# A change to a kernel

A Trainium2 kernel in raw Bass. Each change is traced through the code before it is run; then its result is given, and at the end why.

## The inputs

The reference program's inputs, by name, type and shape:

~~~text
x: float32 [6250, 48]
src: int32 [200000]
dst: int32 [200000]
edge_attr_16: float32 [200000, 16]
edge_attr_40: float32 [200000, 40]
edge_weight: float32 [200000]
node_type_119: int32 [6250]
node_vec: float32 [6250]
L0_gnn_Wq: float32 [4, 48, 48]
L0_gnn_gq: float32 [4, 48]
L0_gnn_bq: float32 [4, 48]
L0_gnn_Wk: float32 [4, 48, 48]
L0_gnn_gk: float32 [4, 48]
L0_gnn_bk: float32 [4, 48]
L0_gnn_Wm: float32 [4, 48, 48]
L0_gnn_Wu: float32 [4, 96, 48]
L0_gnn_go: float32 [4, 48]
L0_gnn_bo: float32 [4, 48]
L0_gnn_F1W: float32 [40, 48]
L0_gnn_F1b: float32 [48]
L0_gnn_F2W: float32 [48, 48]
L0_gnn_F2b: float32 [48]
L0_gnn_gn: float32 [48]
L0_gnn_bn: float32 [48]
L0_gnn_emb: float32 [119, 32]
L0_gnn_adapt: float32 [32, 32]
L1_gnn_W1: float32 [112, 128]
L1_gnn_b1: float32 [128]
L1_gnn_W2: float32 [128, 128]
L1_gnn_b2: float32 [128]
L1_gnn_W3: float32 [128, 48]
L1_gnn_b3: float32 [48]
~~~

## The kernel

This version passes the check below. Parts that the changes do not touch are left out, as marked.

~~~python
from contextlib import ExitStack
import numpy as np
import concourse.bass as bass
from concourse import mybir
F32, I32, BF16 = mybir.dt.float32, mybir.dt.int32, mybir.dt.bfloat16
ALU = mybir.AluOpType
ACT = mybir.ActivationFunctionType
F8 = mybir.dt.float8e4
AX = mybir.AxisListType.X
P = 128
N = 6250
E = 200000
P = 128
N = 6250
E = 200000
NT = -(-N // P)
NP = NT * P
J = 1564
EP = P * J
SORT_J = 2048
# ... lines 21 to 27 left out
C = 34
CHUNKS = J // C
PAIRS = CHUNKS // 2
F = 48
RBF = 40
EF = 16
G = 32
HID = 128
# ... lines 36 to 45 left out
GR = 4
W = P * GR
# ... lines 48 to 55 left out
CHR = 2
HCH = 4
KROW = F + 4
EX = 6
# ... lines 60 to 71 left out
        self.eng, self.sem, self.n, self.base = eng, sem, 0, 0
    def step(self, ins):
        ins.then_inc(self.sem, 1)
        self.n += 1
# ... lines 76 to 80 left out
def column(ap):
    return ap.rearrange("(n a) -> n a", a=1)
class Bitonic:
    def __init__(self, nc, ident, buf, turned, s_ready, s_turned):
        self.nc, self.ident, self.buf, self.turned = nc, ident, buf, turned
# ... lines 86 to 143 left out
def sort_dst(nc, i, k):
    with ExitStack() as ctx:
        ph = Phase(nc, ctx, "sortdst")
        sb, sem = ph.sb, ph.sem
# ... lines 148 to 150 left out
        turned = ph.ps("turned", [P, SORT_J])
# ... lines 152 to 157 left out
        def _(pool):
            nc.gpsimd.iota(prow[:], [[0, 1]], base=0, channel_multiplier=1).then_inc(s_pos, 1)
# ... lines 160 to 166 left out
        def _(act):
# ... lines 168 to 171 left out
            act.dma_start(raw.bitcast(I32)[0:E, EF:], column(i["src"]), allow_slow_non_contiguous=True).then_inc(s_records, 16)
# ... lines 173 to 186 left out
def edge_keys(nc, i, k):
    rows_full, rest = E // J, E % J
    with ExitStack() as ctx:
        ph = Phase(nc, ctx, "keys")
        sb, sem = ph.sb, ph.sem
        both = sb("both", [P, 2, SORT_J], I32)
        ints = [both[:, o, 0:J] for o in range(2)]
        buf = [both[:, o, :].bitcast(F32) for o in range(2)]
        loc = [sb("sloc", [P, J]), sb("dloc", [P, J])]
        blk = [sb("sblk", [P, J]), sb("dblk", [P, J])]
# ... lines 197 to 220 left out
        attr = sb("attr", [P, C * RBF])
        zeros = sb("zeros", [P, C // 2 * F])
# ... lines 223 to 228 stand in the diff
             "s_pad", "s_in", "s_prev", "s_iota", "s_step", "s_gidx", "s_falls", "s_total", "s_key", "s_key0", "s_keyed", "s_spare", "s_sort", "s_zero",
             "s_out", "s_ready", "s_turned", "s_hist", "s_num", "s_flat", "s_mm", "s_mmc", "s_staged", "s_turn", "s_loc", "s_perm", "s_tail"))
        s_attr, s_inv, s_cnt = sem("s_attr"), sem("s_inv"), sem("s_cnt")
        s_lanes = [sem(f"s_lanes{b}") for b in range(2)]
        s_rows, s_put, s_stored, s_hot = ([sem(f"{n}{b}") for b in range(2)] for n in ("s_rows", "s_put", "s_stored", "s_hot"))
        hot = [[work[:, (b * 2 + o) * 850:(b * 2 + o) * 850 + C * NT // 2].bitcast(BF16).rearrange("p (c t) -> p c t", t=NT)
                for o in range(2)] for b in range(2)]
        HC = C // 2
        lane_hot = [both[:, b, 0:HC * P // 2].bitcast(BF16).rearrange("p (c l) -> p c l", l=P) for b in range(2)]
        block_hot = [both[:, b, HC * P // 2:HC * (P + NT) // 2 + 1].bitcast(BF16)[:, 0:HC * NT].rearrange("p (c t) -> p c t", t=NT) for b in range(2)]
        net = Bitonic(nc, k.ident, buf, turned, s_ready, s_turned)
# ... lines 240 to 243 left out
        def _(pool):
# ... lines 245 to 253 left out
            g.iota(gran[:], [[UT * P, 4], [1, P]], base=0, channel_multiplier=P, allow_small_or_imprecise_dtypes=True).then_inc(s_iota, 1)
# ... lines 255 to 293 left out
        def _(act):
# ... lines 295 to 300 left out
            def load(n):
                there = bass.ds(n * (C * RBF), C * RBF)
                act.dma_start(attr[0:112, :], attr_in[0:112, there]).then_inc(s_attr, 16)
                act.dma_start(attr[112:rows_full, :], attr_in[112:rows_full, there]).then_inc(s_attr, 16)
                act.dma_start(attr[rows_full:P, :], attr_tail[:, there]).then_inc(s_attr, 16)
            def fill(n, b, t):
                here = bass.ds(n * C, C)
# ... lines 308 to 311 left out
                nc.scalar.activation(rows[b][:, :, 0:RBF], attr[:].rearrange("p (c w) -> p c w", w=RBF), ACT.Copy).then_inc(s_put[b], 1)
# ... lines 313 to 330 left out
        def _(pe):
# ... lines 332 to 334 left out
            with pe.Fori(0, PAIRS) as n:
                for b in range(2):
                    pe.wait_ge(s_hot[b], n + 1)
# ... lines 338 to 341 left out
            t.transpose(small[0:NT, 0:NT], num[0][0:NT, :], k.ident[0:NT, 0:NT]).then_inc(s_mm, 1)
# ... lines 343 to 346 left out
            t.transpose(small[0:NT, 128:128 + NT], base[1][0:NT, 0:NT], k.ident[0:NT, 0:NT]).then_inc(s_mm, 1)
# ... lines 348 to 352 left out
            t.matmul(small[0:1, 448:448 + NT], final_b[0:NT, :], k.ident[0:NT, 0:NT], start=True, stop=True).then_inc(s_mm, 1)
# ... lines 354 to 369 left out
            t.transpose(small[0:NT, 128:128 + NT], base[0][0:NT, 0:NT], k.ident[0:NT, 0:NT]).then_inc(s_mm, 1)
# ... lines 371 to 378 left out
            with pe.Fori(0, CHUNKS) as n:
                for b in range(2):
                    pe.wait_ge(s_lanes[b], n + 1)
# ... lines 382 to 385 left out
        def _(dve):
# ... lines 387 to 401 left out
            v.memset(zeros[:], 0.0)
            v.memset(pad[:], 0.0)
# ... lines 404 to 409 stand in the diff
                ch.done(v.tensor_scalar(loc[o][:], kf[:], float(-(NT // 2)), 1.0 / NT, ALU.add, ALU.mult))
                ch.done(v.tensor_scalar(loc[o][:], loc[o][:], ROUND, -ROUND, ALU.add, ALU.add))
                ch.done(v.scalar_tensor_tensor(out=blk[o][:], in0=loc[o][:], scalar=float(-NT), in1=kf[:], op0=ALU.mult, op1=ALU.add))
# ... lines 413 to 416 left out
            ch.done(v.scalar_tensor_tensor(out=kf[:], in0=blk[0][:], scalar=float(KB), in1=blk[1][:], op0=ALU.mult, op1=ALU.add))
# ... lines 418 to 432 left out
            n0 = ch.n
            with dve.Fori(0, PAIRS) as t:
# ... lines 435 to 442 stand in the diff
            ch.n, ch.base = n0 + 2 * PAIRS, 0
            ch.done(v.tensor_scalar(num[0][0:1, 0:1], num[0][0:1, 0:1], float(E - EP), None, ALU.add))
# ... lines 445 to 542 left out
            for q in range(4):
# ... lines 544 to 546 left out
                for half in (slice(0, P // 2), slice(P // 2, P)):
                    ch.done(v.tensor_tensor(under, rows_of(level[0:UT, :], P // 2), bc(k.iota[0:UT, half], KB), ALU.is_le))
                    ch.done(v.tensor_tensor(under, under, rows_of(jump[0:UT, :], P // 2), ALU.mult))
# ... lines 550 to 554 left out
            ch.done(v.tensor_scalar(whole, wide[:, 0:NS], float(NS * P), None, ALU.min))
            ch.step(v.tensor_scalar(part, whole, P - 1, None, ALU.bitwise_and))
# ... lines 557 to 570 stand in the diff
            ch.n, ch.base = n0 + 2 * CHUNKS, 0
def bc(ap, n):
    return ap.unsqueeze(2).to_broadcast([ap.shape[0], ap.shape[1], n])
def rows_of(ap, n):
    return ap.unsqueeze(1).to_broadcast([ap.shape[0], n, ap.shape[1]])
# ... lines 576 to 580 left out
class Phase:
    def __init__(self, nc, ctx, tag):
        self.nc, self.ctx, self.tag, self.sems = nc, ctx, tag, []
    def sb(self, name, shape, dt=F32):
        return self.ctx.enter_context(self.nc.sbuf_tensor(f"{self.tag}_{name}", shape, dt))
    def ps(self, name, shape, dt=F32):
        return self.ctx.enter_context(self.nc.psum_tensor(f"{self.tag}_{name}", shape, dt))
    def sem(self, name):
        s = self.ctx.enter_context(self.nc.semaphore(f"{self.tag}_{name}"))
        self.sems.append(s)
        return s
# ... lines 592 to 627 left out
class Projector:
    def __init__(self, ph, ident):
        self.nc, self.ident = ph.nc, ident
# ... lines 631 to 633 left out
        self.s_t, self.s_tc, self.s_p, self.s_pc = (ph.sem(n) for n in ("s_turned", "s_turned_copied", "s_product", "s_product_copied"))
        self.npe = self.nact = self.ndve = 0
    def pe(self, pe, src, K, w, M):
        n0, groups = self.npe, NT // GRP
        for g in range(groups + 1):
            if g < groups:
                i = n0 + g
                if i >= 2:
                    pe.wait_ge(self.s_tc, i - 1)
# ... lines 643 to 645 left out
            if g >= 1:
                i = n0 + g - 1
                pe.wait_ge(self.s_tc, i + 1)
# ... lines 649 to 654 left out
    def act(self, act, K):
        for i in range(self.nact, self.nact + NT // GRP):
# ... lines 657 to 659 left out
            self.nc.scalar.activation(self.st[i % 2][0:K], self.pst[i % 2][0:K], ACT.Copy).then_inc(self.s_tc, 1)
# ... lines 661 to 685 left out
    def dve(self, dve, ch, x, out, gain=None, bias=None):
# ... lines 687 to 700 left out
def constants(nc, k):
    with ExitStack() as ctx:
        ph = Phase(nc, ctx, "const")
# ... lines 704 to 706 left out
        def _(pool):
            g = nc.gpsimd
            g.iota(k.iota[:], [[1, P]], base=0, channel_multiplier=0, allow_small_or_imprecise_dtypes=True)
            g.iota(k.rowstart[:], [[0, 1]], base=0, channel_multiplier=J, allow_small_or_imprecise_dtypes=True).then_inc(s_i, 1)
            g.memset(k.ones[:], 1.0)
            g.memset(k.ident[:], 0.0).then_inc(s, 1)
# ... lines 713 to 715 left out
            g.affine_select(out=k.ident[:], in_=k.ident[:], compare_op=ALU.not_equal, fill=1.0, base=0, pattern=[[-1, P]], channel_multiplier=1).then_inc(s_id, 1)
# ... lines 717 to 719 left out
        def _(dve):
            dve.wait_ge(s_id, 1)
            nc.vector.tensor_copy(k.identb[:], k.ident[:])
            nc.vector.tensor_scalar(k.far[:], k.ident[:], FAR_OFF, None, ALU.mult).then_inc(s_i, 1)
# ... lines 724 to 730 left out
        ins = nc.vector.tensor_tensor_scan(out[:, :, f], keep, val[:, :, f], before[:, f:f + 1], ALU.mult, ALU.add)
# ... lines 732 to 743 left out
def node_inputs(nc, k, i):
    with ExitStack() as ctx:
        ph = Phase(nc, ctx, "nodes")
        emb, embT, adapt = ph.sb("emb", [P, G]), ph.sb("embT", [G, P]), ph.sb("adapt", [G, G])
        both = ph.sb("both", [P, 2 * G])
# ... lines 749 to 754 left out
        ps = ph.ps("ps", [P, 512])
        s_in, s_zero, s_step, s_t, s_tc, s_m, s_both, s_z, s_tab, s_out, s_low, s_log = (
            ph.sem(n) for n in ("s_in", "s_zero", "s_step", "s_t", "s_tc", "s_m", "s_both", "s_z", "s_tab", "s_out", "s_low", "s_log"))
# ... lines 758 to 774 left out
        def _(pe):
            pe.wait_ge(s_in, NIN)
            nc.tensor.transpose(ps[0:G, 0:P], emb[:], k.ident[:]).then_inc(s_t, 1)
            pe.wait_ge(s_tc, 1)
            nc.tensor.matmul(ps[:, P:P + G], embT[:], adapt[:], start=True, stop=True).then_inc(s_m, 1)
# ... lines 780 to 791 left out
        def _(dve):
# ... lines 793 to 799 left out
            dve.sem_inc(s_tc, 1)
# ... lines 801 to 814 left out
def edge_pass(nc, k, i):
    COL = CHR * GR
    X, AD, MU, WT, SL, DL = RBF, RBF + F, RBF + F + G, RBF + TAB0, RBF + TAB0 + 1, RBF + TAB0 + 2
    CHN, TURN, RW = NS // CHR, 4, F + 2
    LOOPS = CHN // TURN
    with ExitStack() as ctx:
        ph = Phase(nc, ctx, "edges")
        two = range(2)
        perm_now = ph.sb("perm_now", [P, TURN, COL], I32)
        rows = [ph.sb(f"rows{b}", [P, COL, REC]) for b in range(TURN)]
        attr = [ph.sb(f"attr{b}", [P, CHR, GR * RBF]) for b in two]
        wt = [ph.sb(f"wt{b}", [P, COL]) for b in two]
        sl = [ph.sb(f"sl{b}", [P, CHR, GR], BF16) for b in two]
        row = [ph.sb(f"row{b}", [P, CHR, W], BF16) for b in two]
        oht = [ph.sb(f"oht{b}", [P, CHR, W // 2], BF16) for b in two]
        oht8 = [oht[b][:].bitcast(F8) for b in two]
        table = [ph.sb(f"table{b}", [P, CHR, 3, G], BF16) for b in two]
        lane = ph.sb("lane", [P, 1])
        hot_s = [ph.sb(f"hot_s{b}", [P, CHR, GR * P // 2], BF16) for b in two]
        hot_s8 = [hot_s[b][:].bitcast(F8).rearrange("p u (c l) -> p (u c) l", c=GR) for b in two]
        gate = [ph.sb(f"gate{b}", [P, COL, F]) for b in two]
        val, rest = ph.sb("val", [P, COL, RW]), ph.sb("rest", [P, COL, RW])
        val3 = [ph.sb(f"val3{b}", [P, COL, 3, RW], BF16) for b in two]
# ... lines 838 to 847 stand in the diff
        (s_w, s_ones, s_step, s_now, s_lane, s_attr, s_taken, s_seen, s_sl, s_slk, s_dl, s_table, s_t, s_tc, s_1, s_1a, s_2, s_2c, s_arg, s_cos,
         s_eq, s_exp, s_dot, s_val, s_seg, s_ev, s_row) = (ph.sem(n) for n in (
             "s_w", "s_ones", "s_step", "s_now", "s_lane", "s_attr", "s_taken", "s_seen", "s_sl", "s_slk", "s_dl", "s_table", "s_t", "s_tc", "s_1", "s_1a",
# ... lines 851 to 867 left out
        def _(pool):
            g = nc.gpsimd
            g.iota(lane[:], [[0, 1]], base=0, channel_multiplier=1, allow_small_or_imprecise_dtypes=True).then_inc(s_lane, 1)
            def step(n, s, t):
                p, b = s % 2, s
                if live(n, 0):
                    pool.wait_ge(s_now, n + 1)
                    after(pool, s_taken, n - 3)
                    after(pool, s_seen, n - 3)
                    pool.sem_inc(s_pool_turn, 1)
                    for c in range(COL):
                        gather(nc, rows[b][:, c, :], k.raw, perm_now[:, b, c:c + 1]).then_inc(s_rows[b], 16)
            steps(pool, step, 0)
# ... lines 881 to 890 stand in the diff
                    at = bass.ds(n * CHR, CHR)
                    sp.wait_ge(s_sl, n + 1)
                    sp.sem_inc(s_sp_turn, 1)
                    sp.dma_start(k.sloc_a.rearrange("u (p c) -> p u c", p=P)[:, at, :], sl[p][:]).then_inc(s_slk, 16)
                    sp.wait_ge(s_attr, n + 1)
                    sp.sem_inc(s_sp_turn, 1)
                    sp.dma_start(k.ea.rearrange("(p u) w -> p u w", p=P)[:, at, :], attr[p][:]).then_inc(s_kept[p], 16)
                    sp.dma_start(k.weights[:, bass.ds(n * COL, COL)], wt[p][:]).then_inc(s_kept[p], 16)
                    sp.wait_ge(s_slk, (n + 1) * 16)
                    sp.sem_inc(s_sp_turn, 1)
                    after(sp, s_eq, n - 1)
                    sp.sem_inc(s_sp_turn, 1)
                    sp.dma_start(row[p][:], k.sloc_a.rearrange("(a u) w -> a u w", a=1)[:, at, :].to_broadcast([P, CHR, W])).then_inc(s_row, 16)
                if live(n, 1):
                    sp.wait_ge(s_eq, n)
                    sp.sem_inc(s_sp_turn, 1)
                    sp.dma_start(k.oht_s.rearrange("(p u) w -> p u w", p=P)[:, bass.ds((n - 1) * CHR, CHR), :], oht[1 - p][:]).then_inc(s_ohk[1 - p], 16)
                if live(n, 2):
                    sp.wait_ge(s_val, n - 1)
                    sp.sem_inc(s_sp_turn, 1)
                    sp.dma_start(k.hot_s.rearrange("(p u) w -> p u w", p=P)[:, bass.ds((n - 2) * CHR, CHR), :], hot_s[p][:]).then_inc(s_hsk[p], 16)
# ... lines 912 to 917 left out
                sp.wait_ge(s_ohk[b], 16 * (CHN // 2))
                sp.wait_ge(s_hsk[b], 16 * (CHN // 2))
# ... lines 920 to 942 stand in the diff
                    after(pe, s_dot, n - 1)
                    pe.sem_inc(s_pe_turn, 1)
                    for u in range(CHR):
                        for c in range(GR):
                            for j in range(3):
                                ins = mm(ps_e[:, u, c * G:(c + 1) * G], oht8[1 - p][:, u, c::GR], table[1 - p][:, u, j, :], start=(j == 0), stop=(j == 2))
                    ins.then_inc(s_exp, 1)
# ... lines 950 to 958 stand in the diff
                    pe.sem_inc(s_pe_turn, 1)
                    for u in range(CHR):
                        for c in range(GR):
                            ins = mm(ps_s[:, u * (3 * RW):(u + 1) * (3 * RW)], hot_s8[p][:, u * GR + c, :], val3[p][:, u * GR + c].rearrange("p j w -> p (j w)"),
                                     start=(c == 0), stop=(c == GR - 1))
                    ins.then_inc(s_seg, 1)
            steps(pe, step, 2)
# ... lines 966 to 972 stand in the diff
                    act.wait_ge(s_dl, n)
                    act.sem_inc(s_taken, 1)
                    after(act, s_exp, n - 2)
                    for u in range(CHR):
                        block_i = act.value_load(k.irow[0:1, bass.ds((n - 1) * CHR + u, 1)], min_val=0, max_val=NT - 1)
# ... lines 978 to 984 stand in the diff
                if live(n, 0):
                    act.wait_ge(s_rows[b], (t + 1) * (16 * COL))
                    after(act, s_kept[p], halves(s, t) * 32)
                    after(act, s_t, n - 1)
                    a(wt[p][:], rows[b][:, :, WT], ACT.Copy)
                    a(attr[p][:].rearrange("p u (c w) -> p (u c) w", w=RBF), rows[b][:, :, 0:RBF], ACT.Copy).then_inc(s_attr, 1)
# ... lines 991 to 997 stand in the diff
            steps(act, step, 2)
        @block.vector
        def _(dve):
            v = nc.vector
            ch = Chain(dve, s_step)
# ... lines 1003 to 1008 stand in the diff
            def list_rows(n, b):
                v.tensor_copy(perm_now[:, b], k.perm[:, bass.ds(n * COL, COL)]).then_inc(s_now, 1)
            for b in range(3):
                list_rows(b, b)
            def step(n, s, t):
                p = s % 2
                st = n * CHR
                if live(n, 0):
                    list_rows(n + 3, (s + 3) % TURN)
                if live(n, 0):
                    r = rows[s]
                    dve.wait_ge(s_rows[s], (t + 1) * (16 * COL))
# ... lines 1021 to 1030 left out
                if live(n, 1):
# ... lines 1032 to 1035 left out
                    v.tensor_scalar(oht8[o], row[o][:], lane[:], None, ALU.is_equal, saturate=False).then_inc(s_eq, 1)
                if live(n, 3):
                    dve.wait_ge(s_seg, n - 2)
                    v.tensor_reduce(k.parts[:, bass.ds((n - 3) * (CHR * RW), CHR * RW)].rearrange("p (u w) -> p u w", u=CHR),
                                    ps_s[:, 0:CHR * 3 * RW].rearrange("p (u j w) -> p u w j", u=CHR, j=3), AX, ALU.add).then_inc(s_ev, 1)
                if live(n, 1):
                    r, o = rows[(s - 1) % TURN], 1 - p
                    dve.wait_ge(s_exp, n)
                    v.tensor_tensor(dot[:].rearrange("p (u c) g -> p u c g", u=CHR), ps_e.rearrange("p u (c g) -> p u c g", g=G),
                                    r[:, :, AD:AD + G].rearrange("p (u c) g -> p u c g", u=CHR), ALU.mult).then_inc(s_dot, 1)
# ... lines 1046 to 1051 left out
                    ch.done(v.tensor_tensor(gate[o][:], gate[o][:], bc(wgt[:], F), ALU.add))
                    ch.step(v.tensor_tensor(cw[o][:], cw[o][:], r[:, :, MU], ALU.mult))
                    ch.step(v.tensor_tensor(gate[o][:], gate[o][:], r[:, :, X:X + F], ALU.mult))
# ... lines 1055 to 1061 stand in the diff
                    split(v, ch, val[:], [val3[o][:, :, j, :] for j in range(3)], rest[:])
                    dve.sem_inc(s_val, 1)
# ... lines 1064 to 1075 left out
def dst_hots(nc, k):
    HALF = NS // (2 * HCH)
    with ExitStack() as ctx:
        ph = Phase(nc, ctx, "hots")
        two = range(2)
# ... lines 1081 to 1087 left out
        lanes, s_taken, s_listed = ph.sb("lanes", [P, NS, GR], BF16), ph.sem("s_taken"), ph.sem("s_listed")
        block = ph.block()
        @block.gpsimd
        def _(pool):
            nc.gpsimd.iota(lane[:], [[0, 1]], base=0, channel_multiplier=1, allow_small_or_imprecise_dtypes=True).then_inc(s_lane, 1)
            for n in range(2 * HALF):
                after(pool, s_taken, n - 1)
                for u in range(n * HCH, (n + 1) * HCH):
                    gather(nc, lanes[:, u, :], k.dloc_a, k.origin[:, u:u + 1]).then_inc(s_got[n % 2], 16)
        @block.scalar
        def _(act):
            def put(n, b, t):
# ... lines 1100 to 1102 left out
                act.dma_start(k.dloc_b.rearrange("(u p) c -> p u c", p=P)[:, at, :], lanes[:, at, :]).then_inc(s_put[b], 16)
# ... lines 1104 to 1117 left out
            act.dma_start(k.lanes_d, lanes[:].rearrange("p u c -> p (u c)")).then_inc(s_listed, 16)
# ... lines 1119 to 1142 left out
        def _(dve):
# ... lines 1144 to 1147 left out
            with dve.Fori(0, HALF) as t:
                for b in two:
                    dve.wait_ge(s_kept[b], (t + 1) * 16)
                    for u in range(HCH):
                        dve.wait_ge(s_bro, (t * 2 + b) * HCH + u + 2)
                        dve.sem_inc(s_dve_turn, 1)
                        v.tensor_scalar(oht8[b][:, u, :], ps_b[u][:], lane[:], None, ALU.is_equal, saturate=False).then_inc(s_eq, 1)
def combine(nc, k, width, softmax, tag, keep_u, erow):
    with ExitStack() as ctx:
        ph = Phase(nc, ctx, tag)
# ... lines 1158 to 1205 left out
def after_first(nc, k, i):
    with ExitStack() as ctx:
        ph = Phase(nc, ctx, "afterfirst")
        norm = Norm(ph)
        gain, bias = ph.sb("gain", [P, F]), ph.sb("bias", [P, F])
        tot, t1 = ph.sb("tot", [P, NT]), ph.sb("t1", [P, NT, F])
        s_step, s_w = ph.sem("s_step"), ph.sem("s_w")
        block = ph.block()
        @block.sync
        def _(sp):
            sp.dma_start(gain[:], i["L0_gnn_gn"].partition_broadcast(P)).then_inc(s_w, 16)
            sp.dma_start(bias[:], i["L0_gnn_bn"].partition_broadcast(P)).then_inc(s_w, 16)
# ... lines 1218 to 1231 left out
def layer_tables(nc, k, i, layer):
    with ExitStack() as ctx:
        ph = Phase(nc, ctx, "tables")
# ... lines 1235 to 1241 left out
        s_w, s_step, s_wt, s_wtc, s_ready, s_q = (ph.sem(n) for n in ("s_w", "s_step", "s_wt", "s_wtc", "s_ready", "s_q"))
        of = lambda name: i[f"L0_gnn_{name}"][bass.ds(layer, 1)]
        line = lambda name: of(name).to_broadcast([P, F])
        with nc.Block() as block:
# ... lines 1246 to 1254 left out
            def _(pe):
                pe.wait_ge(s_ready, 1)
                nc.tensor.transpose(proj_.psp[1][0:F, 0, 0:F], wqk[:, F:], k.ident[0:F, 0:F]).then_inc(s_wt, 1)
# ... lines 1258 to 1306 left out
def expand(nc, k):
    HALF = NS // (2 * EX)
    with ExitStack() as ctx:
        ph = Phase(nc, ctx, "expand")
        two = range(2)
# ... lines 1312 to 1315 left out
        ps = [ph.ps(f"ps{q}", [P, 512]) for q in range(EX)]
# ... lines 1317 to 1385 left out
def attend(nc, k):
    LOOPS = PAIRN // RING
    with ExitStack() as ctx:
        ph = Phase(nc, ctx, "attend")
# ... lines 1390 to 1395 left out
        lane_hot = [ph.sb(f"lane_hot{b}", [P, 2, GR * P // 2], BF16) for b in ring]
# ... lines 1397 to 1402 left out
        turned, sel = ph.sb("turned", [P, P], BF16), ph.sb("sel", [P, 2 * GR, P], BF16)
# ... lines 1404 to 1408 left out
        hot = [ph.sb(f"hot{q}", [P, 2, GR, P]) for q in range(2)]
# ... lines 1410 to 1431 left out
        with nc.Block() as block:
            @block.gpsimd
            def _(pool):
                def step(n, b, t):
                    if live(n, 0):
                        if b % 3 == 0:
                            for s in range(b, b + 3):
                                after(pool, s_rows[s], t * 32)
                            nc.gpsimd.tensor_copy(fetch_now[:, b:b + 3, :].rearrange("p b u -> p (b u)"), k.fetch[:, bass.ds(n * 2, 6)]).then_inc(s_now, 1)
                            pool.wait_ge(s_now, t * 2 + b // 3 + 1)
                        pool.wait_ge(s_seg, n + 1)
                        pool.sem_inc(s_pool_turn, 1)
                        for u in range(2):
                            gather(nc, rows[b][:, u, :], k.krow, fetch_now[:, b, u:u + 1]).then_inc(s_rows[b], 16)
                    if live(n, 4):
                        p = (b - 4) % 3
                        pool.wait_ge(s_most, n - 3)
                        nc.gpsimd.tensor_tensor(k.most[:, bass.ds((n - 4) * 2, 2)], mb[p][:, :, 0], mb[p][:, :, 1], ALU.add).then_inc(s_kept, 1)
# ... lines 1450 to 1457 left out
                def step(n, b, t):
                    if live(n, 0):
                        at = bass.ds(n * 2, 2)
                        sp.wait_ge(s_back, n + 1)
                        sp.dma_start(ea[b][:], k.ea.rearrange("(p u) w -> p u w", p=P)[:, at, :]).then_inc(s_load[b], 16)
                        sp.dma_start(oht[b][:], k.oht_s.rearrange("(p u) w -> p u w", p=P)[:, at, :]).then_inc(s_load[b], 16)
                        sp.wait_ge(s_seg, n + 1)
                        sp.dma_start(lane_hot[b][:], k.hot_s.rearrange("(p u) w -> p u w", p=P)[:, at, :]).then_inc(s_lane[b], 16)
                        after(sp, s_q, n - 1)
                        tables(n + 1, (b + 1) % 3)
# ... lines 1468 to 1471 left out
            def _(pe):
                mm = nc.tensor.matmul
# ... lines 1474 to 1523 left out
                def step(n, b, t):
                    if live(n, 3):
                        p = (b - 3) % 2
                        act.wait_ge(s_arg, n - 2)
                        after(act, s_share, n - 4)
                        nc.scalar.activation(ex[p][:], arg[p][:], ACT.Exp).then_inc(s_exp, 1)
                    if live(n, 1):
                        act.wait_ge(s_turned, n)
                        nc.scalar.activation(turned[:], across[(b - 1) % 2], ACT.Copy).then_inc(s_copied, 1)
                    if live(n, 3):
                        p, r = (b - 3) % 2, (b - 3) % RING
                        act.wait_ge(s_share, n - 2)
                        act.wait_ge(s_seg, n - 4 + RING)
                        act.wait_ge(s_lane[r], (t + (b >= 3)) * 16)
                        act.sem_inc(s_act_turn, 1)
                        for u in range(2):
                            for c in range(GR):
                                ins = nc.scalar.activation(hot[p][:, u, c, :], lane_hot8[r][:, u, c, :], ACT.Copy, scale=share[p][:, u, c:c + 1])
                        ins.then_inc(s_hota, 1)
                    if live(n, 4):
                        act.wait_ge(s_seg, n - 3 + RING)
                        nc.scalar.activation(k.parts[:, bass.ds((n - 4) * (2 * SUMS), 2 * SUMS)].rearrange("p (u w) -> p u w", u=2),
                                             seg2[:, :, 0:SUMS], ACT.Copy).then_inc(s_ev, 1)
# ... lines 1547 to 1554 left out
                def step(n, b, t):
                    one, three = (b - 1) % 3, (b - 3) % 2
                    if live(n, 3):
                        dve.wait_ge(s_exp, n - 2)
                        after(dve, s_hota, n - 4)
                        v.tensor_tensor(share[three][:], ex[three][:], rows4[(b - 3) % RING][:, :, :, KROW - 1], ALU.mult).then_inc(s_share, 1)
                    if live(n, 0):
                        dve.wait_ge(s_rows[b], (t + 1) * 32)
                        dve.wait_ge(s_load[b], (t + 1) * 32)
                        dve.wait_ge(s_q, n + 1)
                        ch.step(v.tensor_tensor(prod[:, :, :, 0:KDOT], q4[b % 2][:, :, :, 0:KDOT], rows4[b][:, :, :, 1:1 + KDOT], ALU.mult))
                        ch.step(v.tensor_tensor(prod[:, :, :, KDOT:], q4[b % 2][:, :, :, KDOT:], ea4[b], ALU.mult))
                        ch.wait()
                        ch.done(v.tensor_reduce(score[b % 3][:].rearrange("p u c -> p (u c)"), prod[:].rearrange("p u c w -> p (u c) w"), AX, ALU.add))
                        ch.done(v.tensor_copy(parted[b % 2][:, 0], score[b % 3][:]))
                        v.tensor_tensor(parted[b % 2][:, 1], score[b % 3][:], parted[b % 2][:, 0], ALU.subtract).then_inc(s_score, 1)
                    if live(n, 2):
                        dve.wait_ge(s_back, n - 1 + RING)
                        ch.done(v.tensor_tensor(arg[b % 2][:], score[(b - 2) % 3][:], back4[:, :, :, 0], ALU.subtract))
                        v.tensor_tensor(arg[b % 2][:], arg[b % 2][:], back4[:, :, :, 1], ALU.subtract).then_inc(s_arg, 1)
                    if live(n, 1):
                        dve.wait_ge(s_top, n)
                        v.tensor_reduce(mraw[:], top[:], AX, ALU.max).then_inc(s_read, 1)
                        dve.wait_ge(s_read, n)
                        after(dve, s_kept, n - 3)
                        ch.done(v.tensor_scalar(mb[one][:, :, 0], mraw[:], -FAR_OFF, None, ALU.add))
                        v.scalar_tensor_tensor(out=mb[one][:, :, 1], in0=mraw[:], scalar=-FAR_OFF, in1=mb[one][:, :, 0], op0=ALU.add, op1=ALU.subtract).then_inc(s_most, 1)
# ... lines 1582 to 1596 left out
        ph = Phase(nc, ctx, "update")
# ... lines 1598 to 1603 left out
        s_w, s_step, s_wt, s_wtc, s_prod, s_ready = (ph.sem(n) for n in ("s_w", "s_step", "s_wt", "s_wtc", "s_prod", "s_ready"))
# ... lines 1605 to 1652 left out
        ph = Phase(nc, ctx, "dstedges")
# ... lines 1654 to 1668 left out
        ph = Phase(nc, ctx, f"unpack{o}")
# ... lines 1670 to 1696 left out
        ph = Phase(nc, ctx, "dstrec")
# ... lines 1698 to 1737 left out
        ph = Phase(nc, ctx, f"segments{o}")
# ... lines 1739 to 1793 left out
def collect(nc, k, o, res, W, tail, out, softmax, tag):
    with ExitStack() as ctx:
        ph = Phase(nc, ctx, tag)
        here, fixed = ph.sb("here", [P, W]), ph.sb("fixed", [P, W])
# ... lines 1798 to 1800 left out
        s_step, s_here, s_diag, s_row, s_arg, s_exp, s_w, s_wT, s_wTc, s_c, s_fixed, s_put, s_got = (
            ph.sem(n) for n in ("s_step", "s_here", "s_diag", "s_row", "s_arg", "s_exp", "s_w", "s_wT", "s_wTc", "s_c", "s_fixed", "s_put", "s_got"))
# ... lines 1803 to 1866 left out
        ph = Phase(nc, ctx, f"next{stage}")
# ... lines 1868 to 1870 left out
        s_step, s_tab, s_out, s_w, s_zero, s_x = (ph.sem(n) for n in ("s_step", "s_tab", "s_out", "s_w", "s_zero", "s_x"))
# ... lines 1872 to 1940 left out
def mlp_pass(nc, k, i):
    X = 2 * F + EF
    with ExitStack() as ctx:
        ph = Phase(nc, ctx, "mlp")
# ... lines 1945 to 1951 left out
        w1, w2, w3 = ph.sb("w1", [X, HID]), ph.sb("w2", [HID, HID]), ph.sb("w3", [HID, F])
        b1, b2 = ph.sb("b1", [HID, 1]), ph.sb("b2", [HID, 1])
        xT, h1, h2 = ([ph.sb(f"{n}{b}", [P, COLS * P]) for b in range(2)] for n in ("xT", "h1", "h2"))
        ps_t, ps_1, ps_2, ps_3 = ([ph.ps(f"{n}{b}", [P, 512]) for b in range(2)] for n in ("ps_t", "ps_1", "ps_2", "ps_3"))
        s_w, s_init, s_staged, s_step, s_join, s_turn = (ph.sem(n) for n in ("s_w", "s_init", "s_staged", "s_step", "s_join", "s_turn"))
        s_rows, s_load, s_joined, s_free, s_sums, s_stored = ([ph.sem(f"{n}{b}") for b in range(2)] for n in ("s_rows", "s_load", "s_joined", "s_free", "s_sums", "s_stored"))
        s_t, s_tc, s_1, s_1a, s_2, s_2a, s_3, s_3c = (ph.sem(n) for n in ("s_t", "s_tc", "s_1", "s_1a", "s_2", "s_2a", "s_3", "s_3c"))
# ... lines 1959 to 1990 left out
        def _(pe):
# ... lines 1992 to 1994 left out
            with pe.Fori(0, PAIRS) as t:
                for b in range(2):
                    pe.wait_ge(s_rows[b], (t + 1) * (16 * C))
                    pe.wait_ge(s_join, t * 2 + b + 1)
                    for s in range(STEPS + 3):
                        n = (t * 2 + b) * STEPS + s
                        q = (b * STEPS + s) % 2
                        if s < STEPS:
                            pe.wait_ge(s_tc, n + 1)
# ... lines 2004 to 2006 left out
                        if 1 <= s <= STEPS:
                            w = cols(s - 1) * P
                            pe.wait_ge(s_tc, n + 2)
                            if s == STEPS:
                                pe.sem_inc(s_free[b], 1)
                            pe.wait_ge(s_1a, n)
                            nc.tensor.matmul(ps_1[1 - q][:, 0:w], w1[:], xT[1 - q][0:X, 0:w], start=True, stop=True).then_inc(s_1, 1)
                        if 2 <= s <= STEPS + 1:
                            w = cols(s - 2) * P
                            pe.wait_ge(s_1a, n + 1)
                            pe.wait_ge(s_2a, n - 1)
                            nc.tensor.matmul(ps_2[q][:, 0:w], w2[:], h1[q][:, 0:w], start=True, stop=True).then_inc(s_2, 1)
# ... lines 2019 to 2025 left out
        def _(act):
            act.sem_inc(s_1a, 2)
            act.sem_inc(s_2a, 2)
            act.sem_inc(s_tc, 2)
            act.wait_ge(s_w, 96)
            with act.Fori(0, PAIRS) as t:
                for b in range(2):
                    for s in range(STEPS + 2):
                        n = (t * 2 + b) * STEPS + s
                        q = (b * STEPS + s) % 2
                        if s < STEPS:
                            w = cols(s) * P
                            act.wait_ge(s_t, n + 1)
                            nc.scalar.activation(xT[q][0:X, 0:w], ps_t[q][0:X, 0:w], ACT.Copy).then_inc(s_tc, 1)
                        if 1 <= s <= STEPS:
                            w = cols(s - 1) * P
                            act.wait_ge(s_1, n)
                            nc.scalar.activation(h1[1 - q][:, 0:w], ps_1[1 - q][:, 0:w], ACT.Relu, bias=b1[:]).then_inc(s_1a, 1)
                        if s >= 2:
                            w = cols(s - 2) * P
                            act.wait_ge(s_2, n - 1)
                            nc.scalar.activation(h2[q][:, 0:w], ps_2[q][:, 0:w], ACT.Relu, bias=b2[:]).then_inc(s_2a, 1)
# ... lines 2048 to 2081 left out
def spread(nc, k, weighted):
    CHN, RINGS = NS // EX, 4
    with ExitStack() as ctx:
        ph = Phase(nc, ctx, "spread1" if weighted else "spread0")
        two, ring = range(2), range(RINGS)
# ... lines 2087 to 2090 left out
        ps = [ph.ps(f"ps{u}", [P, 512]) for u in range(EX)]
# ... lines 2092 to 2110 left out
            def step(n, r, t):
                if not isinstance(n, int) or n + 2 < CHN:
                    sp.wait_ge(s_exp, (n + 1) * EX)
                    load(n + 2, r % 2)
                store(n, r)
# ... lines 2116 to 2122 left out
            def step(n, r, t):
                b = r % 2
                after(pool, s_exp, (n - 1) * EX)
                for u in range(EX // 2, EX):
                    block_i = pool.value_load(k.irow[0:1, bass.ds(n * EX + u, 1)], min_val=0, max_val=NT - 1)
                    ins = nc.gpsimd.tensor_copy(table[b][:, u], k.y3[:, :, bass.ds(block_i * F, F)])
                ins.then_inc(s_taken, 1)
# ... lines 2130 to 2132 left out
            def step(n, r, t):
                b = r % 2
                after(act, s_exp, (n - 1) * EX)
                for u in range(EX // 2):
                    block_i = act.value_load(k.irow[0:1, bass.ds(n * EX + u, 1)], min_val=0, max_val=NT - 1)
                    ins = nc.scalar.activation(table[b][:, u], k.y3[:, :, bass.ds(block_i * F, F)], ACT.Copy)
                ins.then_inc(s_table, 1)
# ... lines 2140 to 2142 left out
            def step(n, r, t):
                b = r % 2
                pe.wait_ge(s_load[b], (t * (RINGS // 2) + r // 2 + 1) * 16)
                pe.wait_ge(s_table, n + 1)
                pe.wait_ge(s_taken, n + 1)
                for u in range(EX):
                    after(pe, s_ev, (n - 1) * EX + u + 1)
                    pe.sem_inc(s_pe_turn, 1)
                    for c in range(GR):
                        for j in range(3):
                            ins = nc.tensor.matmul(ps[u][:, c * F:(c + 1) * F], oht8[b][:, u, c::GR], table[b][:, u, j, :], start=(j == 0), stop=(j == 2))
                    ins.then_inc(s_exp, 1)
# ... lines 2155 to 2158 left out
            def step(n, r, t):
                after(dve, s_kept[r], t * 16)
                for u in range(EX):
                    dve.wait_ge(s_exp, n * EX + u + 1)
                    got = ps[u][:, 0:GR * F]
                    if weighted:
                        ins = v.tensor_tensor(out[r][:, u, :].rearrange("p (c f) -> p c f", f=F), got.rearrange("p (c f) -> p c f", f=F),
                                              bc(k.w_a[:, bass.ds((n * EX + u) * GR, GR)], F), ALU.mult)
                    else:
                        ins = v.tensor_copy(out[r][:, u, :], got)
                    ins.then_inc(s_ev, 1)
            steps(dve, step)
def tally(nc, k, tag):
    CHN, RINGS = NS // EX, 4
    LOOPS = CHN // RINGS
    with ExitStack() as ctx:
        ph = Phase(nc, ctx, tag)
        two, ring = range(2), range(RINGS)
        rows = [ph.sb(f"rows{r}", [P, EX, GR * F]) for r in ring]
        hot = [ph.sb(f"hot{b}", [P, EX * GR, P], BF16) for b in two]
        parts3 = [ph.sb(f"parts3{b}", [P, EX * GR, 3, F], BF16) for b in two]
# ... lines 2180 to 2185 stand in the diff
        def steps(eng, step):
            for r in ring:
# ... lines 2188 to 2196 left out
            def step(n, r, t):
                pool.wait_ge(s_now, n + 1)
                after(pool, s_low, n - RINGS + 1)
                pool.sem_inc(s_pool_turn, 1)
                for u in range(EX):
                    gather(nc, rows[r][:, u, :], k.rows_a, origin_now[:, r, u:u + 1]).then_inc(s_rows[r], 16)
# ... lines 2203 to 2205 left out
            def step(n, r, t):
                b = r % 2
                pe.wait_ge(s_low, n + 1)
                after(pe, s_ev, n - 1)
                for u in range(EX):
                    for c in range(GR):
                        ins = nc.tensor.matmul(ps[b][:, u, 0:3 * F], hot[b][:, u * GR + c, :], parts3[b][:, u * GR + c].rearrange("p j f -> p (j f)"),
                                               start=(c == 0), stop=(c == GR - 1))
                ins.then_inc(s_seg, 1)
            steps(pe, step)
        @block.scalar
        def _(act):
            def step(n, r, t):
                b = r % 2
                act.wait_ge(s_rows[r], (t + 1) * (16 * EX))
                after(act, s_seg, n - 1)
                nc.scalar.activation(parts3[b][:, :, 0, :], rest[r], ACT.Copy).then_inc(s_high, 1)
                act.wait_ge(s_rest, n + 1)
                nc.scalar.activation(parts3[b][:, :, 1, :], rest[r], ACT.Copy).then_inc(s_mid, 1)
            steps(act, step)
        @block.vector
        def _(dve):
# ... lines 2228 to 2230 left out
            def evict(n, b):
                dve.wait_ge(s_seg, n + 1)
                v.tensor_reduce(k.parts[:, bass.ds(n * (EX * F), EX * F)].rearrange("p (u f) -> p u f", f=F),
                                ps[b][:, :, 0:3 * F].rearrange("p u (j f) -> p u f j", j=3), AX, ALU.add).then_inc(s_ev, 1)
            def step(n, r, t):
                b = r % 2
                after(dve, s_seg, n - 1)
                if not isinstance(n, int) or n + 3 < CHN:
# ... lines 2239 to 2250 stand in the diff
            evict(CHN - 1, 1)
            dve.wait_ge(s_ev, CHN)
class Shared:
    pass
def program(nc, i, out):
# ... lines 2256 to 2259 left out
    k.tail_attr = dram("tail_attr", [J, RBF])
# ... lines 2261 to 2273 left out
        sb = lambda n, s, d=F32: ctx.enter_context(nc.sbuf_tensor(n, s, d))
        k.ident, k.ones, k.iota = sb("ident", [P, P]), sb("ones", [P, P]), sb("iota", [P, P])
# ... lines 2276 to 2341 left out
        k.w_a, k.dloc = sb("w_a", [P, NS * GR]), sb("dloc", [P, NS * GR], BF16)
# ... lines 2343 to 2371 left out
~~~

## The check

Each version is built for the chip and then run in the instruction-level simulator with its race detector on. The run must end, and the outputs must be finite and agree with the reference within bounds. A version can fail by a data race, a semaphore race, a deadlock, NaN or inf, wrong values, a read of memory that it has not written, or a refusal by the build. The simulator fills memory that was never written with NaN and refuses most reads of bytes that still belong to an earlier tile.

## Change 1, to the kernel above

~~~diff
--- before.py
+++ after.py
@@ -223,6 +223,7 @@
         pad = sb("pad", [(EP - E) // 2, 2 * RBF])
         turned = ph.ps("turned", [P, SORT_J])
         hist = [ph.ps(f"hist{b}", [P, 512]) for b in range(2)]
+        numbers = turned[:, 0:P]
         small, wide = (ph.ps(n, [P, 512]) for n in ("small", "wide"))
         (s_pad, s_in, s_prev, s_iota, s_step, s_gidx, s_falls, s_total, s_key, s_key0, s_keyed, s_spare, s_sort, s_zero,
          s_out, s_ready, s_turned, s_hist, s_num, s_flat, s_mm, s_mmc, s_staged, s_turn, s_loc, s_perm, s_tail) = (sem(n) for n in (
@@ -404,6 +405,7 @@
             v.memset(rows[0][:, :, RBF + TAB0 + 4:], 0.0)
             ch.done(v.memset(rows[1][:, :, RBF + TAB0 + 4:], 0.0))
             dve.sem_inc(s_zero, 1)
+            ch.step(v.tensor_copy(numbers, k.iota[:]))
             dve.wait_ge(s_in, 144)
             for o in range(2):
                 ch.done(v.tensor_copy(kf[:], ints[o]))
@@ -435,8 +437,8 @@
                 ch.n, ch.base = n0, t * 2
                 for b in range(2):
                     here = bass.ds((t * 2 + b) * C, C)
-                    v.tensor_tensor(hot[b][0], bc(blk[0][:, here], NT), rows_of(k.iota[:, 0:NT], C), ALU.is_equal)
-                    v.tensor_tensor(hot[b][1], bc(blk[1][:, here], NT), rows_of(k.iota[:, 0:NT], C), ALU.is_equal).then_inc(s_hot[b], 1)
+                    v.tensor_tensor(hot[b][0], bc(blk[0][:, here], NT), rows_of(numbers[:, 0:NT], C), ALU.is_equal)
+                    v.tensor_tensor(hot[b][1], bc(blk[1][:, here], NT), rows_of(numbers[:, 0:NT], C), ALU.is_equal).then_inc(s_hot[b], 1)
                 for b in range(2):
                     dve.wait_ge(s_hist, t * 2 + b + 1)
                     ch.done(v.tensor_tensor(num[0][0:NT, :], num[0][0:NT, :], hist[b][0:NT, 0:NT], ALU.add))
@@ -557,14 +559,15 @@
             ch.done(v.tensor_scalar(k.origin[:], whole, 7, None, ALU.logical_shift_right))
             ch.done(v.tensor_scalar(part, part, float(NS + 1), None, ALU.mult))
             ch.done(v.tensor_tensor(k.origin[:], k.origin[:], part, ALU.add))
+            ch.step(v.tensor_copy(numbers, k.iota[:]))
             ch.done(v.memset(k.count[0][:], 0.0))
             n0 = ch.n
             with dve.Fori(0, CHUNKS) as t:
                 ch.n, ch.base = n0, t * 2
                 for b in range(2):
                     here = bass.ds((t * 2 + b) * HC, HC)
-                    v.tensor_tensor(lane_hot[b], bc(loc[1][:, here], P), rows_of(k.iota[:], HC), ALU.is_equal)
-                    v.tensor_tensor(block_hot[b], bc(blk[1][:, here], NT), rows_of(k.iota[:, 0:NT], HC), ALU.is_equal).then_inc(s_lanes[b], 1)
+                    v.tensor_tensor(lane_hot[b], bc(loc[1][:, here], P), rows_of(numbers, HC), ALU.is_equal)
+                    v.tensor_tensor(block_hot[b], bc(blk[1][:, here], NT), rows_of(numbers[:, 0:NT], HC), ALU.is_equal).then_inc(s_lanes[b], 1)
                 for b in range(2):
                     dve.wait_ge(s_cnt, t * 2 + b + 1)
                     ch.done(v.tensor_tensor(k.count[0][:], k.count[0][:], hist[b][:, 0:NT], ALU.add))
@@ -838,10 +841,12 @@
         dot = ph.sb("dot", [P, COL, G])
         near, phase_, cw = ([ph.sb(f"{n}{b}", [P, COL]) for b in two] for n in ("near", "phase", "cw"))
         turn, wgt = ph.sb("turn", [P, COL]), ph.sb("wgt", [P, COL])
-        w1, w2, b1 = ph.sb("w1", [RBF, F]), ph.sb("w2", [F + 1, F]), ph.sb("b1", [F, 1])
+        w1, w2, b1 = ph.sb("w1", [2 * RBF, 2 * F]), ph.sb("w2", [2 * F + 1, 2 * F]), ph.sb("b1", [2 * F, 1])
         half = ph.sb("half", [P, 1])
-        eT, act1 = ph.sb("eT", [RBF, CHR, W]), ph.sb("act1", [64, CHR, W])
-        ps_t, ps_1 = ph.ps("ps_t", [P, CHR, 512]), ph.ps("ps_1", [P, CHR, 512])
+        PAIR = GR // 2
+        eT, act1 = ph.sb("eT", [2 * RBF, CHR * PAIR, P]), ph.sb("act1", [2 * F + 1, CHR * PAIR, P])
+        ps_t, ps_1 = ph.ps("ps_t", [P, CHR * PAIR, P]), ph.ps("ps_1", [P, CHR * PAIR, P])
+        numbers = ph.ps("numbers", [P, 512])[:, 0:P]
         ps_2, ps_s = (ph.ps(n, [P, 512]) for n in ("ps_2", "ps_s"))
         ps_e2 = ph.ps("ps_e", [P, 512])
         ps_e = ps_e2[:, 0:CHR * P].rearrange("p (u w) -> p u w", u=CHR)
@@ -881,10 +886,12 @@
         @block.sync
         def _(sp):
             sp.wait_ge(s_ones, 1)
-            sp.dma_start(w1[:], i["L0_gnn_F1W"]).then_inc(s_w, 16)
-            sp.dma_start(w2[0:F, :], i["L0_gnn_F2W"]).then_inc(s_w, 16)
-            sp.dma_start(w2[F:F + 1, :], i["L0_gnn_F2b"].rearrange("(a n) -> a n", a=1)).then_inc(s_w, 16)
-            sp.dma_start(b1[:], column(i["L0_gnn_F1b"])).then_inc(s_w, 16)
+            for q in two:
+                f = slice(q * F, (q + 1) * F)
+                sp.dma_start(w1[q * RBF:(q + 1) * RBF, f], i["L0_gnn_F1W"]).then_inc(s_w, 16)
+                sp.dma_start(w2[f, f], i["L0_gnn_F2W"]).then_inc(s_w, 16)
+                sp.dma_start(w2[2 * F:2 * F + 1, f], i["L0_gnn_F2b"].rearrange("(a n) -> a n", a=1)).then_inc(s_w, 16)
+                sp.dma_start(b1[f, :], column(i["L0_gnn_F1b"])).then_inc(s_w, 16)
             def step(n, s, t):
                 p = s % 2
                 if live(n, 0):
@@ -920,23 +927,22 @@
         @block.tensor
         def _(pe):
             mm = nc.tensor.matmul
-            pe.wait_ge(s_w, 64)
+            pe.wait_ge(s_w, 128)
             def step(n, s, t):
                 p = s % 2
                 if live(n, 0):
                     pe.wait_ge(s_attr, n + 1)
                     pe.sem_inc(s_pe_turn, 1)
                     for u in range(CHR):
-                        for c in range(GR):
-                            ins = nc.tensor.transpose(ps_t[0:RBF, u, c * P:(c + 1) * P], attr[p][:, u, c * RBF:(c + 1) * RBF], k.ident[:])
+                        for c in range(PAIR):
+                            ins = nc.tensor.transpose(ps_t[0:2 * RBF, u * PAIR + c, :], attr[p][:, u, c * 2 * RBF:(c + 1) * 2 * RBF], k.ident[:])
                     ins.then_inc(s_t, 1)
                 if live(n, 1):
                     pe.wait_ge(s_1a, n)
                     after(pe, s_2c, n - 1)
                     pe.sem_inc(s_pe_turn, 1)
-                    for u in range(CHR):
-                        for c in range(GR):
-                            ins = mm(ps_2[:, (u * GR + c) * F:(u * GR + c + 1) * F], act1[0:F + 1, u, c * P:(c + 1) * P], w2[:], start=True, stop=True)
+                    for c in range(CHR * PAIR):
+                        ins = mm(ps_2[:, c * 2 * F:(c + 1) * 2 * F], act1[:, c, :], w2[:], start=True, stop=True)
                     ins.then_inc(s_2, 1)
                     pe.wait_ge(s_table, n)
                     pe.wait_ge(s_eq, n)
@@ -950,9 +956,7 @@
                 if live(n, 0):
                     pe.wait_ge(s_tc, n + 1)
                     pe.sem_inc(s_pe_turn, 1)
-                    for u in range(CHR):
-                        ins = mm(ps_1[0:F, u, :], w1[:], eT[:, u, :], start=True, stop=True)
-                    ins.then_inc(s_1, 1)
+                    mm(ps_1[0:2 * F].rearrange("p c g -> p (c g)"), w1[:], eT[:].rearrange("p c g -> p (c g)"), start=True, stop=True).then_inc(s_1, 1)
                 if live(n, 2):
                     pe.wait_ge(s_val, n - 1)
                     after(pe, s_ev, n - 2)
@@ -966,7 +970,7 @@
         @block.scalar
         def _(act):
             a = nc.scalar.activation
-            act.wait_ge(s_w, 64)
+            act.wait_ge(s_w, 128)
             def step(n, s, t):
                 p, b = s % 2, s
                 if live(n, 1):
@@ -978,7 +982,7 @@
                         ins = a(table[1 - p][:, u], k.emb3[:, :, bass.ds(block_i * G, G)], ACT.Copy)
                     ins.then_inc(s_table, 1)
                     act.wait_ge(s_t, n)
-                    a(eT[:], ps_t[0:RBF], ACT.Copy).then_inc(s_tc, 1)
+                    a(eT[:], ps_t[0:2 * RBF], ACT.Copy).then_inc(s_tc, 1)
                 if live(n, 2):
                     act.wait_ge(s_2, n - 1)
                     a(gate[p][:], ps_2[:, 0:COL * F].rearrange("p (c f) -> p c f", f=F), ACT.Copy).then_inc(s_2c, 1)
@@ -991,7 +995,7 @@
                     a(k.dl_a[:, bass.ds(n * COL, COL)], rows[b][:, :, DL], ACT.Copy).then_inc(s_dl, 1)
                 if live(n, 1):
                     act.wait_ge(s_1, n)
-                    a(act1[0:F], ps_1[0:F], ACT.Silu, bias=b1[:]).then_inc(s_1a, 1)
+                    a(act1[0:2 * F], ps_1[0:2 * F], ACT.Silu, bias=b1[:]).then_inc(s_1a, 1)
                     after(act, s_seen, n - 2)
                     act.wait_ge(s_arg, n)
                     a(cw[1 - p][:], phase_[1 - p][:], ACT.Sin, bias=half[:], scale=-np.pi / 6.0).then_inc(s_cos, 1)
@@ -1003,6 +1007,9 @@
             v.memset(half[:], float(np.pi / 2))
             v.memset(val[:], 1.0)
             v.memset(k.dl_a[:, NS * GR:], 255.0)
+            ch.step(v.memset(w1[:], 0.0))
+            ch.step(v.memset(w2[:], 0.0))
+            ch.step(v.tensor_copy(numbers, k.iota[:]))
             ch.done(v.memset(act1[:], 1.0))
             dve.sem_inc(s_ones, 1)
             dve.wait_ge(s_lane, 1)
@@ -1055,7 +1062,7 @@
                     after(dve, s_seg, n - 2)
                     after(dve, s_hsk[o], (halves(s, t) - (p == 0)) * 16)
                     dve.sem_inc(s_dve_turn, 1)
-                    ch.step(v.tensor_tensor(hot_s8[o], bc(r[:, :, SL], P), rows_of(k.iota[:], COL), ALU.is_equal, saturate=False))
+                    ch.step(v.tensor_tensor(hot_s8[o], bc(r[:, :, SL], P), rows_of(numbers, COL), ALU.is_equal, saturate=False))
                     ch.done(v.tensor_copy(val[:, :, F], r[:, :, MU]))
                     ch.done(v.tensor_tensor(val[:, :, 0:F], gate[o][:], bc(cw[o][:], F), ALU.mult))
                     dve.sem_inc(s_seen, 1)
@@ -2180,6 +2187,7 @@
         rest = [rows[r][:].rearrange("p u (c f) -> p (u c) f", f=F) for r in ring]
         origin_now = ph.sb("origin_now", [P, RINGS, EX], I32)
         ps = [ph.ps(f"ps{b}", [P, EX, 256]) for b in two]
+        lanes, s_lanes = ph.ps("lanes", [P, P]), ph.sem("s_lanes")
         s_now, s_hot, s_high, s_rest, s_mid, s_low, s_seg, s_ev, s_pool_turn = (ph.sem(n) for n in (
             "s_now", "s_hot", "s_high", "s_rest", "s_mid", "s_low", "s_seg", "s_ev", "s_pool_turn"))
         s_rows = [ph.sem(f"s_rows{r}") for r in ring]
@@ -2239,12 +2247,16 @@
                     listed(n + 3, (r + 3) % RINGS)
                 dve.wait_ge(s_high, n + 1)
                 v.tensor_tensor(rest[r], rest[r], parts3[b][:, :, 0, :], ALU.subtract).then_inc(s_rest, 1)
-                v.tensor_tensor(hot[b][:], bc(k.dloc[:, bass.ds(n * (EX * GR), EX * GR)], P), rows_of(k.iota[:], EX * GR), ALU.is_equal).then_inc(s_hot, 1)
+                for u in range(EX):
+                    ins = v.tensor_tensor(hot[b][:, u * GR:(u + 1) * GR, :], bc(k.dloc[:, bass.ds(n * (EX * GR) + u * GR, GR)], P), rows_of(lanes[:], GR), ALU.is_equal)
+                ins.then_inc(s_hot, 1)
                 dve.wait_ge(s_mid, n + 1)
                 dve.wait_ge(s_hot, n + 1)
                 v.tensor_tensor(parts3[b][:, :, 2, :], rest[r], parts3[b][:, :, 1, :], ALU.subtract).then_inc(s_low, 1)
                 if not isinstance(n, int) or n > 0:
                     evict(n - 1, 1 - b)
+            v.tensor_copy(lanes[:], k.iota[:]).then_inc(s_lanes, 1)
+            dve.wait_ge(s_lanes, 1)
             for r in range(3):
                 listed(r, r)
             steps(dve, step)
~~~

### Trace

1. The hunks in order.
- 223: `numbers = turned[:, 0:P]`, a view of PSUM tensor `turned`, fp32 columns 0..127.
- 404: VectorE copies `k.iota` into `numbers` by `ch.step`.
- 435: the `hot[b]` compares read `numbers[:, 0:NT]`.
- 557: a second copy into `numbers`; `lane_hot` and `block_hot` read it.
- 838: `w1` [80, 96], `w2` [97, 96], `b1` [96, 1], `eT` [80, 4, 128], `act1` [97, 4, 128]; `ps_t`, `ps_1` become [128, 4, 128]; new PSUM `numbers`.
- 881: eight weight DMAs on `s_w`.
- 920, 950: TensorE waits `s_w` 128; paired transposes and matmuls.
- 966, 978, 991: ScalarE waits 128; `eT` and `act1` take 80 and 96 partitions.
- 1003: memsets of `w1`, `w2`, a copy into `numbers`.
- 1055: `hot_s8` reads `numbers`.
- 2180, 2239: PSUM `lanes`, semaphore `s_lanes`; the `hot` compare splits into six.

2. PSUM space. `edge_keys` gains only a view: `turned` 4 banks, `hist` 2, `small` and `wide` 2, still 8. In `edge_pass`, `ps_t` and `ps_1` shrink from 2 banks to 4 × 128 × 4 = 2048 bytes each; with `numbers`, `ps_2`, `ps_s`, `ps_e` the total is 6 banks. In `tally`, each `ps[b]` is 6 × 256 × 4 = 6144 bytes, 3 banks, so the two take banks 0..5. `lanes` is 512 bytes, allocated after 12288 bytes, so it starts bank 6. All three fit.

3. Operand legality. The Trainium skill, PSUM — Partial Sum Buffer, allows VectorE at most one PSUM tensor input, 4-byte writes only, and warns that two engines on one bank and quadrant collide. Each compare has one PSUM input (`numbers` or `lanes`) beside an SBUF one (`blk`, `loc`, `r`, `k.dloc`), and writes to SBUF. The copies write fp32. No GpSimd instruction and no DMA in the diff names these tensors.

4. First copy in `edge_keys`. Is the write finished before the first read? `ch.step` attaches an increment of the chain semaphore; `ch.done` follows on `tensor_copy(kf[:], ints[o])` and several more before the loop. The body of `done` is left out; the pattern `ch.step`, `ch.step`, `ch.wait()` in `attend` shows the chain count covering all stepped instructions. The read of `numbers` at t = 0 comes many chain waits later. The extra step precedes `n0 = ch.n`, so the loop base includes it: trip t uses base 2t on top of the new `n0`, through t = 22 (PAIRS = 23), then `n0 + 46`.

5. Does the sort touch `turned` while `numbers` is live? `Bitonic` receives `buf`, `turned`, `s_ready`, `s_turned`; its body is left out. On TensorE the printed order is the PAIRS loop, the `small` work, then the CHUNKS loop; the sort call is not printed. The printed data narrow it down. `buf` aliases `both`, which holds `ints`, read by `tensor_copy(kf[:], ints[o])` after the first copy. A TensorE pass over `buf` must follow the keys, formed at `scalar_tensor_tensor(out=kf[:], in0=blk[0][:], ...)`. VectorE's PAIRS loop of 23 trips contains only compares and histogram adds, so no sort stage of VectorE runs inside it. Whether a TensorE transpose into `turned` can start before the loop ends depends on where `s_ready` is raised, which is not printed. TensorE itself is held in its own loop by `pe.wait_ge(s_hot[b], n + 1)`, and the last such wait (n = 22, b = 1) is met only when the last compare reading `numbers` completes. Anything TensorE issues after its loop is therefore ordered behind those reads.

6. Second copy. The sort overwrites `turned`, hence the refill. `lane_hot` and `block_hot` alias `both`, so the unchanged loop already needed the sort finished with `buf` before writing there, and the copy sits two instructions ahead of that loop. `ch.done(v.memset(k.count[0][:], 0.0))` stands between copy and first read, and `n0` is taken after it. In the CHUNKS loop TensorE's printed partner is `hist[b]`, other banks than `turned`. Indices: HC = 17, last `here` is 91 × 17 = 1547 to 1564 = J.

7. Weights in `edge_pass`. The memsets of `w1` and `w2` are stepped before `ch.done(v.memset(act1[:], 1.0))` and `dve.sem_inc(s_ones, 1)`; `sp.wait_ge(s_ones, 1)` precedes all DMAs, so zeros land first. Destinations are disjoint: `w1[0:40, 0:48]`, `w1[40:80, 48:96]`, `w2[0:48, 0:48]`, `w2[48:96, 48:96]`, `w2[96:97]` in two halves, `b1[0:48]`, `b1[48:96]`. Eight DMAs give 8 × 16 = 128, the full count, and both `pe.wait_ge(s_w, 128)` and `act.wait_ge(s_w, 128)` use it. Off-diagonal blocks hold zero, so no NaN enters.

8. Arithmetic. Transpose (u, c) reads `attr[p][:, u, 80c:80c+80]`: c = 0 gives 0..80, c = 1 gives 80..160 = GR × RBF. Output slot u × 2 + c has edge group 2c in rows 0..39 and 2c + 1 in rows 40..79. The first matmul has K = 80, M = 96, N = 512, one bank; rows 0..47 serve the even group, 48..95 the odd. Silu writes `act1[0:96]` from partition 0; partition 96 keeps the 1.0 of the memset and meets the bias row. The second matmul has K = 97, M = 128, N = 96, columns 96c..96c + 96, last 288..384. Slot c' = 2u + c puts group 2c at column (4u + 2c) × 48, matching the old `(u * GR + c) * F` layout that `gate` reads. Each matmul has `start=True, stop=True`, so cleared bits lose nothing.

9. Waits in `edge_pass`. None is removed: `s_t`, `s_2`, `s_1` still rise once per step, on the last instruction. The Trainium skill, TensorE: Matmul & The Clock Gate, states that matmuls end in program order. `ps_t` and `ps_1` were guarded as whole tensors and stay so. For `ps_t`: transposes of step n + 1 wait `s_attr` n + 2 and follow `pe.wait_ge(s_tc, n + 1)` of step n, which covers ScalarE's read. `numbers` has a full 512-column bank touched by VectorE alone, written before the `ch.done` above.

10. `tally`. `tensor_copy(lanes[:], ...)` increments `s_lanes` and `dve.wait_ge(s_lanes, 1)` precedes `steps`. The six compares write disjoint `hot[b][:, 4u:4u+4]` and read `k.dloc` at 24n + 4u, the same span as before. `s_hot` rises on the sixth only; the Trainium skill, PSUM — Partial Sum Buffer, calls the VectorE queue strict FIFO, which gives issue order. TensorE reads `hot[b]` after `s_low`, raised by a later VectorE instruction behind `dve.wait_ge(s_hot, n + 1)`. The earlier five write separate bytes that VectorE never reads. `after(dve, s_seg, n - 1)` still guards reuse of `hot[b]`. The five extra dynamic offsets per step use more registers; the Trainium skill does not say where that limit lies.

11. Weighing. No printed line yields a certain fault. The riskiest new access is `numbers` aliasing `turned`: the first use is closed by `pe.wait_ge(s_hot[b], n + 1)`, the second by the refill and `ch.done(v.memset(k.count[0][:], 0.0))`. Residual risks are the unseen sort placement and register use in `tally`. The version is expected to pass.

Verdict before the run: it passes the check (chance of passing: 66 in 100).

### Result

The version passed the check. It also gave the right result on a Trainium2 chip.

## Why change 1 passed

A near version failed with a data race:

~~~text
PsumBankConflict: PSUM bank conflict (core 0): PE WRITE(keys_hist0) and the earlier DVE READ(keys_hist0) both use PSUM bank 4, partitions 0-31, and nothing orders them: the earlier instruction is DVE instruction #60 and engine PE is only synchronized with DVE instructions through #58.
Prior Instruction I-1745 : DVE TensorTensor out=[dt.bfloat16@keys_work_set+5100:[[6800, 128], [1, 1666]]] in=[dt.float32@keys_dblk_set:R[DVE_tmp_1746][[1564, 128], [1, 34], [0, 49]], dt.float32@keys_hist0_set+128:[[512, 128], [0, 34], [1, 49]]] op=AluOpType.is_equal  update:S[keys_s_hot1]++1
[cut]
~~~

From that version to this one:

~~~diff
--- before.py
+++ after.py
@@ -224,5 +224,5 @@
         turned = ph.ps("turned", [P, SORT_J])
         hist = [ph.ps(f"hist{b}", [P, 512]) for b in range(2)]
-        numbers = hist[0][:, 128:128 + P]
+        numbers = turned[:, 0:P]
         small, wide = (ph.ps(n, [P, 512]) for n in ("small", "wide"))
         (s_pad, s_in, s_prev, s_iota, s_step, s_gidx, s_falls, s_total, s_key, s_key0, s_keyed, s_spare, s_sort, s_zero,
@@ -560,4 +560,5 @@
             ch.done(v.tensor_scalar(part, part, float(NS + 1), None, ALU.mult))
             ch.done(v.tensor_tensor(k.origin[:], k.origin[:], part, ALU.add))
+            ch.step(v.tensor_copy(numbers, k.iota[:]))
             ch.done(v.memset(k.count[0][:], 0.0))
             n0 = ch.n
@@ -846,5 +847,5 @@
         eT, act1 = ph.sb("eT", [2 * RBF, CHR * PAIR, P]), ph.sb("act1", [2 * F + 1, CHR * PAIR, P])
         ps_t, ps_1 = ph.ps("ps_t", [P, CHR * PAIR, P]), ph.ps("ps_1", [P, CHR * PAIR, P])
-        numbers = ph.ps("numbers", [P, P])
+        numbers = ph.ps("numbers", [P, 512])[:, 0:P]
         ps_2, ps_s = (ph.ps(n, [P, 512]) for n in ("ps_2", "ps_s"))
         ps_e2 = ph.ps("ps_e", [P, 512])
@@ -1007,7 +1008,7 @@
             v.memset(val[:], 1.0)
             v.memset(k.dl_a[:, NS * GR:], 255.0)
-            v.memset(w1[:], 0.0)
-            v.memset(w2[:], 0.0)
-            ch.step(v.tensor_copy(numbers[:], k.iota[:]))
+            ch.step(v.memset(w1[:], 0.0))
+            ch.step(v.memset(w2[:], 0.0))
+            ch.step(v.tensor_copy(numbers, k.iota[:]))
             ch.done(v.memset(act1[:], 1.0))
             dve.sem_inc(s_ones, 1)
@@ -1062,5 +1063,5 @@
                     after(dve, s_hsk[o], (halves(s, t) - (p == 0)) * 16)
                     dve.sem_inc(s_dve_turn, 1)
-                    ch.step(v.tensor_tensor(hot_s8[o], bc(r[:, :, SL], P), rows_of(numbers[:], COL), ALU.is_equal, saturate=False))
+                    ch.step(v.tensor_tensor(hot_s8[o], bc(r[:, :, SL], P), rows_of(numbers, COL), ALU.is_equal, saturate=False))
                     ch.done(v.tensor_copy(val[:, :, F], r[:, :, MU]))
                     ch.done(v.tensor_tensor(val[:, :, 0:F], gate[o][:], bc(cw[o][:], F), ALU.mult))
~~~

The weak point is the PSUM bank that holds `numbers` in `edge_keys`. In the PAIRS loop VectorE issues the compares for b = 0 and b = 1 back to back. TensorE waits `pe.wait_ge(s_hot[b], n + 1)` per half, so after `s_hot[0]` it may write `hist[0]` while the b = 1 compares still read `numbers`.

The near version had `numbers = hist[0][:, 128:128 + P]`. Its message names PE WRITE(keys_hist0) against I-1745, the DVE compare that updates `keys_s_hot1`, in bank 4, partitions 0-31: DVE #60, with TensorE synchronized only through #58. The columns read start at 128, apart from `hist[b][0:NT, 0:NT]`, and that does not help. The deciding rule is in the Trainium skill, PSUM — Partial Sum Buffer: two engines on one bank and quadrant collide even at different addresses. The message agrees.

`numbers = turned[:, 0:P]` moves the read into `turned`, 2048 × 4 = 8192 bytes, four banks allocated before `hist`. In the PAIRS loop `hist[0]` is then read by VectorE only behind `dve.wait_ge(s_hist, t * 2 + b + 1)`, as in the original kernel. `turned` is also handed to `Bitonic`, so the second `ch.step(v.tensor_copy(numbers, k.iota[:]))` likely restores the values before the CHUNKS loop; no run is shown with `numbers` in `turned` and without this copy.

The trace in hindsight. Steps 5 and 6 decided it: TensorE's later work sits behind `pe.wait_ge(s_hot[b], n + 1)`, and step 6 noted that `hist[b]` lies in other banks than `turned`. Step 5 did not state that bank separation for the PAIRS loop, where the near version failed. Steps 4 and 6 rested on the unprinted `ch.done`. Step 5 and step 6's "The sort overwrites `turned`" rested on the unprinted `Bitonic` body. Step 10 left register use open. The simulator pass shows no unordered sort access to `numbers` and no register refusal; the separate chip run gave the right result.

To carry over. When a constant that VectorE reads in a loop is moved into PSUM, check that no TensorE write in that loop targets the same bank and quadrant without a wait covering the last read; different columns do not separate them. If the bank is borrowed from another tensor, check that the constant is rewritten after that tensor's use.
